# A change to a kernel

A Trainium2 kernel in raw Bass. Each change is traced through the code before it is run; then its result is given, and at the end why.

## The inputs

From the reference program:

~~~python
kernel_name = 'mk_seq_preln_d1_jaxref_r4_a7e169'
~~~

The reference program's inputs, by name, type and shape:

~~~text
L0_attn_x: float32 [4, 512, 512]
L0_attn_w_qkv: float32 [512, 1536]
L0_attn_w_out: float32 [512, 512]
L0_attn_ln_scale: float32 [32]
L0_attn_ln_bias: float32 [32]
L0_ffn_gate_weight: float32 [16, 512]
L0_ffn_expert_bias: float32 [16]
L0_ffn_gate_proj: float32 [16, 256, 512]
L0_ffn_up_proj: float32 [16, 256, 512]
L0_ffn_down_proj: float32 [16, 512, 256]
L0_ffn_shared_gate: float32 [256, 512]
L0_ffn_shared_up: float32 [256, 512]
L0_ffn_shared_down: float32 [512, 256]
~~~

## The kernel

This version passes the check below. Parts that the changes do not touch are left out, as marked.

~~~python
from contextlib import ExitStack
import numpy as np
import concourse.bass as bass
from concourse import mybir
F32 = mybir.dt.float32
F16 = mybir.dt.float16
I32 = mybir.dt.int32
ALU = mybir.AluOpType
ACT = mybir.ActivationFunctionType
AX_X = mybir.AxisListType.X
P = 128
B, N, E = 4, 512, 512
H, D = 16, 32
HG = P // D
NG = H // HG
T = B * N
MB = N // P
EC = E // P
NX, TOPK, NGR, GTOP = 16, 4, 4, 2
GSZ = NX // NGR
FF = 256
FC = FF // P
ROUTE_SCALE = 2.5
EPS = 1e-5
TB = T // P
RT = T * TOPK // P + NX
NT = TB + RT
WC = 32
XW = E + WC
XS, WS = 1024.0, 256.0
HMAX = 4096.0
NC6 = EC + FC
HC = NC6 // 2
PIECE = HC * E // 2
JB = T // P
NCOL = NX * JB
CH = NCOL // P
NEG = 1.0e30
class Tile:
    def __init__(self, r, lo):
        self.r, self.lo, self.par = r, lo, lo % 2
    def at(self, d=0):
        return self.lo + d if self.r is None else self.r * 2 + (self.lo + d)
    def plus(self, d):
        return Tile(self.r, self.lo + d)
    def uses(self, d=0):
        return self.lo // 2 + 1 + d if self.r is None else self.r + (self.lo // 2 + 1 + d)
    def is_(self, n):
        return self.r is None and self.lo == n
    def below(self, n):
        return self.r is None and self.lo < n
    def shared(self):
        return self.lo < TB
def tile_pairs(eng, lo, hi, step):
    with eng.Fori(0, (hi - lo) // 2) as r:
        step(Tile(r, lo))
        step(Tile(r, lo + 1))
def constants():
    c = {}
# ... lines 60 to 71 left out
    c["tie16"] = np.tile((e[None, :] < e[:, None]).reshape(1, NX * NX), (P, 1))
    g = np.arange(NGR)
    c["tie4"] = np.tile((g[None, :] < g[:, None]).reshape(1, NGR * NGR), (P, 1))
    c["iota"] = np.tile(np.arange(NCOL)[None, :], (P, 1))
# ... lines 76 to 82 left out
def build(nc, x, w_qkv, w_out, ln_scale, ln_bias, gate_w, expert_bias, w_experts, cst, out):
    ctx = ExitStack()
    with ctx:
        sb = lambda n, s, d=F32: ctx.enter_context(nc.sbuf_tensor(n, s, d))
        sem = lambda n: ctx.enter_context(nc.semaphore(n))
        x1_dram = nc.dram_tensor("x1_scratch", [TB, P, E], F32, kind="Internal").ap()
        xn_dram = nc.dram_tensor("xn_scratch", [T + P, XW], I32, kind="Internal").ap()
        w16_dram = nc.dram_tensor("w16_scratch", [(NX + 1) * P, 2, NC6, E], F16, kind="Internal").ap()
        EW = EC * 2 * FF
        arena = sb("arena", [P, (NX + 1) * EW])
        EARLY = 5
        SPLIT = 3
# ... lines 95 to 98 left out
        def over(shape):
            n = int(np.prod(shape))
            a = arena[:, top[0]:top[0] + n]
            top[0] += n
            assert top[0] <= (NX + 1) * EW
            return a.rearrange("p (a b) -> p a b", a=shape[0]) if len(shape) == 2 else a
        gu = arena[:].bitcast(F16).rearrange("p (e h c n) -> p e h c n", e=NX + 1, h=2, c=EC)
        wqkv = over([EC, 3 * E])
# ... lines 107 to 112 left out
        C = {k: sb("c_" + k, [P, v.shape[1]]) for k, v in cst.items()}
# ... lines 114 to 122 left out
        seen = sb("seen", [P, MB + 1, NX])
        row_id = sb("row_id", [P, RT], I32)
        expert_id = sb("expert_id", [P, RT], I32)
        oh4 = sb("oh4", [P, MB * TOPK * NX])
        tmp4 = sb("tmp4", [P, MB])
        tile_hot = sb("tile_hot", [P, CH, RT])
        d16, d16i, d2 = sb("d16", [P, 2, NX]), sb("d16i", [P, 2, NX], I32), sb("d2", [P, 3, CH])
        free = sb("free", [P, RT])
        att = ExitStack()
        sa = lambda n, s, d=F32: att.enter_context(nc.sbuf_tensor(n, s, d))
        xin = sa("xin", [P, MB, E])
        vtok = sa("vtok", [P, MB, E])
        qkn = sa("qkn", [P, 2 * E])
        s_p4 = sa("s_p4", [P, 2, HG, N])
        t1, t2 = s_sq[:, 0:2, :].rearrange("p j n -> p (j n)"), s_sq[:, 2:4, :].rearrange("p j n -> p (j n)")
        xn2 = s_p4[:, 0]
        x2T = s_p4[:, 1, 0:2, :].rearrange("p j (c n) -> p j c n", c=EC)
        ra = sa("ra", [P, MB * TOPK, P], F16)
        rb = sa("rb", [P, MB * TOPK, NCOL], F16)
        cmp = rb[:].rearrange("p i n -> p (i n)").bitcast(F32)
        cmp1, cmp2 = cmp[:, 0:MB * NX * NX], cmp[:, MB * NX * NX:2 * MB * NX * NX]
        st = sa("st", [P, MB, 6])
        mv = sa("mv", [P, MB, 2])
        sd = sa("sd", [P, MB])
        hs = sa("hs", [P, 3, 2 * H])
        rec = qkn[:, 0:N]
        xn16 = vtok[:].rearrange("p m e -> p (m e)").bitcast(F16).rearrange("p (m h e) -> p m h e", m=MB, h=2)
        attT = xnT
        sc, bi, mb, rank, ws = (sa(n, [P, MB, NX]) for n in ("sc", "bi", "mb", "rank", "ws"))
        sel = sa("sel", [P, MB, NX])
        gp = sa("gp", [P, 8, MB * NGR * 2])
        ek = sa("ek", [P, MB, TOPK])
        ki = sa("ki", [P, 3, MB * TOPK], I32)
        kf = sa("kf", [P, 2, MB * TOPK])
        tok4 = sa("tok4", [P, MB])
        att.close()
        moe = ExitStack()
        sm = lambda n, s, d=F32: moe.enter_context(nc.sbuf_tensor(n, s, d))
        xg = sm("xg", [P, 2, XW], I32)
        x1r = sm("x1r", [P, 2, E])
        wd = sm("wd", [P, 2, 2, FC, E], F16)
        xgT = sm("xgT", [P, 2, 2 * EC, P], F16)
        sg = sm("sg", [P, 2, FF])
        hh = sm("hh", [P, 2, FF])
        h16 = sm("h16", [P, 2, 2, FF], F16)
        hsc = sm("hsc", [P, 2, 4])
        hT = sm("hT", [P, 2, 2 * FC, P], F16)
        yy = sm("yy", [P, 2, E])
        gidx = sm("gidx", [P, 2], I32)
        sidx = sm("sidx", [P, 1], I32)
        wr = sm("wr", [P, 2])
        moe.close()
        bank = [ctx.enter_context(nc.psum_tensor(f"bank{i}", [P, 512], F32)) for i in range(8)]
        quad = lambda bk: bk[:].rearrange("p (c n) -> p c n", c=4)
        oct16 = lambda bk: bk[:].bitcast(F16).rearrange("p (c n) -> p c n", c=8)
        consts_in, wqkv_in, wout_in, experts_in = map(sem, ("consts_in", "wqkv_in", "wout_in", "experts_in"))
        stage_in = [sem("stage_in0"), sem("stage_in1")]
        halves_out = [sem("halves_out0"), sem("halves_out1")]
        hi_done, lo_done, xhi_done, xn16_ready, up_used = map(sem, (
            "hi_done", "lo_done", "xhi_done", "xn16_ready", "up_used"))
        xin_in, xres_in, x1_out, xn2_out = map(sem, ("xin_in", "xres_in", "x1_out", "xn2_out"))
        memset_done = sem("memset_done")
        var1, std1, xn_ready = sem("var1"), sem("std1"), sem("xn_ready")
        xT_ps, xT_sb, qkv_ps = sem("xT_ps"), sem("xT_sb"), sem("qkv_ps")
        rope_parts, rotated, mean_ready, centred, squares, hvar, hstd, hrstd, qkn_ready = map(sem, (
            "rope_parts", "rotated", "mean_ready", "centred", "squares", "hvar", "hstd", "hrstd", "qkn_ready"))
        v_sb, qkT_ps, qkT_sb = sem("v_sb"), sem("qkT_ps"), sem("qkT_sb")
        scores_ps, sq_done, p4_done, p4_masked, pv_done, att_done = map(sem, (
            "scores_ps", "sq_done", "p4_done", "p4_masked", "pv_done", "att_done"))
        proj_ps, x1_ready, var2, std2, xn2_ready = map(sem, ("proj_ps", "x1_ready", "var2", "std2", "xn2_ready"))
        x2T_ps, x2T_sb, logits_ps, scores_sig, sel_ready, pos_ps, ab_ready, tab_ps = map(sem, (
            "x2T_ps", "x2T_sb", "logits_ps", "scores_sig", "sel_ready", "pos_ps", "ab_ready", "tab_ps"))
        count_ps, tiles_known, ids_ps, ids_ready = map(sem, (
            "count_ps", "tiles_known", "ids_ps", "ids_ready"))
        weights_ready, weights_out, zeros_out, weights_here = map(sem, (
            "weights_ready", "weights_out", "zeros_out", "weights_here"))
        chain = sem("chain")
        xg_in = [sem("xg_in0"), sem("xg_in1")]
        rows_in = [sem("rows_in0"), sem("rows_in1")]
        wd_in = [sem("wd_in0"), sem("wd_in1")]
        added = sem("added")
        gT_ps, gT_sb, gu_ps, silu_done, h_ready, hT_ps, hT_sb, y_ps, y_sb = map(sem, (
            "gT_ps", "gT_sb", "gu_ps", "silu_done", "h_ready", "hT_ps", "hT_sb", "y_ps", "y_sb"))
        x1r_in = [sem("x1r_in0"), sem("x1r_in1")]
        fin_out = [sem("fin_out0"), sem("fin_out1")]
        NCST = len(cst) + 6
        block = ctx.enter_context(nc.Block())
        FIRST = 9
        def all_tiles(eng, step, routing):
            for t in range(FIRST):
                step(Tile(None, t))
                routing(t)
            tile_pairs(eng, FIRST, TB - 1, step)
            for t in range(TB - 1, TB + 3):
                step(Tile(None, t))
            tile_pairs(eng, TB + 3, NT - 1, step)
            step(Tile(None, NT - 1))
        @block.sync
        def _(sp):
            sp.dma_start(xin[:], x[0]).then_inc(xin_in, 16)
            for k, v in cst.items():
                sp.dma_start(C[k][:], v).then_inc(consts_in, 16)
            for j in range(HG):
                if j < 2:
                    sp.dma_start(ln_s[64 * j:64 * j + 64, :], ln_scale[64 * j:64 * j + 64, :]).then_inc(consts_in, 16)
                else:
                    sp.dma_start(ln_b[64 * j - 128:64 * j - 64, :], ln_bias[64 * j - 128:64 * j - 64, :]).then_inc(consts_in, 16)
            sp.dma_start(gwT[:], gate_w).then_inc(consts_in, 16)
            sp.dma_start(ebias[:], expert_bias).then_inc(consts_in, 16)
            sp.dma_start(wqkv, w_qkv).then_inc(wqkv_in, 16)
            sp.dma_start(xres[:], x[0]).then_inc(xres_in, 16)
            sp.dma_start(wout, w_out).then_inc(wout_in, 16)
            sp.wait_ge(memset_done, 1)
            zeros = s_p4[:, 0, 0:2, :].rearrange("p j n -> p (j n)")
            sp.dma_start(xn_dram[T:T + P, :], zeros[:, 0:XW].bitcast(I32)).then_inc(weights_out, 16)
            sp.dma_start(out[T:T + P, :], zeros[:, 0:E]).then_inc(zeros_out, 16)
            def load_half(n):
                if n >= 2:
                    sp.wait_ge(lo_done, 2 * (n - 1))
                e, j = divmod(n, 2)
                sp.dma_start(stage[:, j], w_experts[e][:, j]).then_inc(stage_in[j], 16)
            def store_half(n):
                sp.wait_ge(lo_done, 2 * (n + 1))
                e, j = divmod(n, 2)
                sp.dma_start(w16_dram[e * P:e * P + P, :, HC * j:HC * j + HC, :].rearrange("p h c n -> p h (c n)"),
                             halves[:, j]).then_inc(halves_out[j], 16)
            def load_expert(e):
                sp.dma_start(gu[:, bass.ds(e, 1)].rearrange("p a h c n -> p (a h) (c n)"),
                             w16_dram[bass.ds(e * P, P), :, 0:EC, :].rearrange("p h c n -> p h (c n)")
                             ).then_inc(experts_in, 16)
            def store_weights(b):
                sp.wait_ge(weights_ready, b + 1)
                sp.dma_start(xn_dram[N * b:N * b + N, E:XW].rearrange("(m p) e -> p m e", p=P),
                             wrow[:].bitcast(I32)).then_inc(weights_out, 16)
            NH = 2 * (NX + 1)
            load_half(0)
            load_half(1)
            for b in range(B):
# ... lines 261 to 275 left out
                sp.dma_start(xn_dram[N * b:N * b + N, 0:E].rearrange("(m p) e -> p m e", p=P),
                             xn16.rearrange("p m h e -> p m (h e)").bitcast(I32)).then_inc(xn2_out, 16)
                if b + 1 < B:
                    sp.wait_ge(x1_out, 16 * (b + 1))
                    sp.dma_start(xres[:], x[b + 1]).then_inc(xres_in, 16)
            def load_rows(t):
                k = t.par
                if not t.below(2):
                    sp.wait_ge(gT_ps, t.at(-1))
                sp.dma_start(xg[:, k, 0:E], xn_dram[bass.ds(t.at() * P, P), 0:E]).then_inc(rows_in[k], 16)
            def load_residual(t):
                sp.dma_start(x1r[:, t.par], x1_dram[bass.ds(t.at(), 1)].rearrange("m p e -> p (m e)")
                             ).then_inc(x1r_in[t.par], 16)
            def store_result(t):
                sp.wait_ge(y_sb, t.at(1))
                sp.dma_start(out[bass.ds(t.at() * P, P), :], yy[:, t.par]).then_inc(fin_out[t.par], 16)
            def load_down(t):
                k = t.par
                if not t.below(2):
                    sp.wait_ge(y_ps, t.at(-1))
                e = 0 if t.shared() else sp.value_load(expert_id[0:1, bass.ds(t.at(-TB), 1)], min_val=0, max_val=NX)
                sp.dma_start(wd[:, k].rearrange("p h c n -> p h (c n)"),
                             w16_dram[bass.ds(e * P, P), :, EC:NC6, :].rearrange("p h c n -> p h (c n)")
                             ).then_inc(wd_in[k], 16)
            def shared_step(t):
                if not t.is_(TB - 2):
                    load_rows(t.plus(2))
                if not t.is_(0):
                    store_result(t.plus(-1))
                    load_residual(t.plus(1))
            def shared_and_expert(t):
                shared_step(t)
                load_expert(t.at(EARLY - 1))
# ... lines 309 to 311 left out
            for t in range(2):
                load_rows(Tile(None, t))
                load_down(Tile(None, t))
                load_residual(Tile(None, t))
            for n in range(NH - 2, NH):
                store_half(n)
            shared_step(Tile(None, 0))
            for j in range(2):
                sp.wait_ge(halves_out[j], 16 * (NX + 1))
            LATE = NX + 1 - EARLY
            tile_pairs(sp, 1, 1 + LATE, shared_and_expert)
            store_weights(B - 1)
            for t in range(1 + LATE, TB - 1):
                shared_step(Tile(None, t))
            sp.wait_ge(ids_ready, 1)
            load_down(Tile(None, TB))
            for t in range(TB - 2, TB):
                store_result(Tile(None, t))
            load_down(Tile(None, TB + 1))
            tile_pairs(sp, TB + 2, NT, load_down)
        @block.tensor
        def _(pe):
            pe.wait_ge(consts_in, 16 * NCST)
            pe.wait_ge(memset_done, 1)
            def transposed_rows(b, src, ready, m, done, copied):
                pe.wait_ge(ready, b * MB + (m + 1))
                if m >= 2:
                    pe.wait_ge(copied, b * MB + (m - 1))
                for c in range(EC):
                    mm = pe.transpose(quad(bank[4 + m % 2])[:, c], src[:, m, c * P:c * P + P], ident)
                mm.then_inc(done, 1)
            def qkv(b, m):
                pe.wait_ge(xT_sb, b * MB + (m + 1))
                for w in range(3):
                    if m:
                        pe.wait_ge(*((rope_parts, b * MB + m) if w < 2 else (v_sb, b * MB + m)))
                    for c in range(EC):
                        mm = pe.matmul(bank[w][:], xnT[:, c, m * P:m * P + P], wqkv[:, c, w * E:w * E + E],
                                       start=(c == 0), stop=(c == EC - 1))
                    mm.then_inc(qkv_ps, 1)
            def qk_transposes(b, m):
                pe.wait_ge(qkn_ready, b * MB + (m + 1))
                if m:
                    pe.wait_ge(qkT_sb, b * (2 * MB) + 2 * m)
                for w in range(2):
                    for g in range(NG):
                        mm = pe.transpose(quad(bank[6 + w])[:, g], qkn[:, w * E + g * P:w * E + g * P + P], ident)
                    mm.then_inc(qkT_ps, 1)
            def logits(b, m):
                pe.wait_ge(x2T_sb, b * MB + (m + 1))
                for c in range(EC):
                    mm = pe.matmul(bank[3][:, m * NX:m * NX + NX], x2T[:, m % 2, c, :], gwT[:, c, :],
                                   start=(c == 0), stop=(c == EC - 1))
                if m == MB - 1:
                    mm.then_inc(logits_ps, 1)
            def places(b, bk=bank[4]):
                pe.wait_ge(sel_ready, b + 1)
                for m in range(MB):
                    o = bk[:, m * NX:m * NX + NX]
                    pe.matmul(o, C["before"][:], sel[:, m, :], start=True, stop=False)
                    mm = pe.matmul(o, ones[:], seen[:, m, :], start=False, stop=True)
                mm.then_inc(pos_ps, 1)
            def table(b, bk=bank[5]):
                pe.wait_ge(ab_ready, b + 1)
                for h in range(CH):
                    for i in range(MB * TOPK):
                        mm = pe.matmul(bk[:, h * P:h * P + P], rb[:, i, h * P:h * P + P], ra[:, i, :],
                                       start=(i == 0), stop=(i == MB * TOPK - 1))
                mm.then_inc(tab_ps, 1)
            def sequence(b, before):
# ... lines 382 to 403 left out
                for i in range(NG * MB + 1):
                    if i == 0 and before is not None:
                        pe.wait_ge(scores_sig, b)
                    if i < NG * MB:
                        g, kb = divmod(i, MB)
                        for j in range(HG):
# ... lines 410 to 412 left out
                            pe.matmul(bank[j][:, 0:N - P * kb], kT[r, g, P * kb:P * kb + P], qT[r, g, P * kb:N],
                                      start=True, stop=True).then_inc(scores_ps, 1)
                    if i:
                        g, kb = divmod(i - 1, MB)
                        if kb == 0 and g:
                            pe.wait_ge(att_done, b * NG + g)
                        for j in range(HG):
# ... lines 420 to 422 left out
                            pe.matmul(bank[6][r, P * kb:N], vtok[:, kb, (g * HG + j) * D:(g * HG + j) * D + D], p4,
                                      start=(kb == 0), stop=(kb == MB - 1), skip_group_check=True)
                            mm = pe.matmul(bank[7][r, P * kb:N], ones[:, 0:D], p4,
                                           start=(kb == 0), stop=(kb == MB - 1), skip_group_check=True)
                        mm.then_inc(pv_done, 1)
                    if before is not None:
# ... lines 429 to 447 left out
            def gather_T(t):
                k = t.par
                if t.shared():
                    pe.wait_ge(rows_in[k], t.uses() * 16)
                else:
                    pe.wait_ge(xg_in[k], t.plus(-TB).uses() * 16)
                if not t.below(2):
                    pe.wait_ge(gT_sb, t.at(-1))
                for c in range(2 * EC):
                    mm = pe.transpose(oct16(bank[k])[:, c], xg[:, k, 0:E].bitcast(F16)[:, c * P:c * P + P], ident16[:])
                mm.then_inc(gT_ps, 1)
            def gate_up(t, e, chunks):
                k = t.par
                for c in chunks:
                    for xh, wh in ((0, 0), (0, 1), (1, 0)):
                        w = gu[:, 0, wh, c, :] if e is None else gu[:, bass.ds(e, 1), wh, c, :]
                        mm = pe.matmul(bank[2 + k][:], xgT[:, k, xh * EC + c, :], w,
                                       start=(c == 0 and xh + wh == 0), stop=(c == EC - 1 and xh == 1))
                return mm
            def hidden_T(t):
                k = t.par
                pe.wait_ge(h_ready, t.at(1))
                if not t.below(1):
                    pe.wait_ge(hT_sb, t.at())
                for c in range(2 * FC):
                    mm = pe.transpose(oct16(bank[4])[:, c], h16[:, k, c // FC, (c % FC) * P:(c % FC) * P + P], ident16[:])
                mm.then_inc(hT_ps, 1)
            def down(t):
                k = t.par
                pe.wait_ge(hT_sb, t.at(1))
                pe.wait_ge(wd_in[k], 16 if t.shared() else t.plus(-TB).uses(1) * 16)
                if not t.below(2):
                    pe.wait_ge(y_sb, t.at(-1))
                for c in range(FC):
                    for hh_, wh in ((0, 0), (0, 1), (1, 0)):
                        mm = pe.matmul(bank[5 + k][:], hT[:, k, hh_ * FC + c, :], wd[:, k, wh, c, :],
                                       start=(c == 0 and hh_ + wh == 0), stop=(c == FC - 1 and hh_ == 1))
                mm.then_inc(y_ps, 1)
            def step(t):
                e = None if t.shared() else pe.value_load(expert_id[0:1, bass.ds(t.at(-TB), 1)], min_val=0, max_val=NX)
                if t.is_(TB):
                    pe.wait_ge(experts_in, 16 * (NX + 1))
                if not t.is_(NT - 1):
                    gather_T(t.plus(1))
                pe.wait_ge(gT_sb, t.at(1))
                if not t.below(2):
                    pe.wait_ge(h_ready, t.at(-1))
                gate_up(t, e, range(EC - 1))
                if not t.is_(0):
                    hidden_T(t.plus(-1))
                gate_up(t, e, range(EC - 1, EC)).then_inc(gu_ps, 1)
                if not t.is_(0):
                    down(t.plus(-1))
            def routing(t):
                if t == 2:
# ... lines 503 to 505 left out
                elif t == 6:
                    pe.wait_ge(sel_ready, B + 1)
                    pe.matmul(bank[7][:, 0:NX], ones[:], seen[:, 0, :], start=True, stop=True).then_inc(count_ps, 1)
                elif t == 7:
                    pe.wait_ge(tiles_known, 1)
                    for h in range(CH):
                        pe.matmul(bank[7][:, 0:RT], slot_tab[:, h, :], tile_hot[:, h, :], start=(h == 0), stop=(h == CH - 1))
                    for h in range(CH):
                        mm = pe.matmul(bank[7][:, RT:2 * RT], C["col_id"][:, h * P:h * P + P], tile_hot[:, h, :],
                                       start=(h == 0), stop=(h == CH - 1))
                    mm.then_inc(ids_ps, 1)
                    pe.wait_ge(ids_ready, 1)
            pe.wait_ge(experts_in, 16 * EARLY)
            gather_T(Tile(None, 0))
            all_tiles(pe, step, routing)
            hidden_T(Tile(None, NT - 1))
            down(Tile(None, NT - 1))
        @block.scalar
        def _(act):
            act.wait_ge(consts_in, 16 * NCST)
            act.wait_ge(memset_done, 1)
            def split_hi(j, q):
                a = slice(q * PIECE, q * PIECE + PIECE)
                act.activation(halves[:, j, 0, a], stage[:, j, a], ACT.Copy, scale=WS).then_inc(hi_done, 1)
            def split_next(b, i):
                j, q = i // 2 % 2, i % 2
                if q == 0:
                    act.wait_ge(stage_in[j], b * (16 * MB) + 16 * (i // 4 + 1))
                    if i >= 4 or not isinstance(b, int):
                        act.wait_ge(halves_out[j], b * (16 * MB) + 16 * (i // 4))
                split_hi(j, q)
            def copy_rows(b, m):
                act.wait_ge(x2T_ps, b * MB + (m + 1))
                act.activation(x2T[:, m % 2], quad(bank[4 + m % 2]), ACT.Copy).then_inc(x2T_sb, 1)
            def gate_scores(b):
                act.wait_ge(logits_ps, b + 1)
                act.activation(sc[:].rearrange("p m e -> p (m e)"), bank[3][:, 0:MB * NX], ACT.Sigmoid).then_inc(scores_sig, 1)
            def qkT(b, m):
                for w, dst in enumerate((qT, kT)):
                    act.wait_ge(qkT_ps, b * (2 * MB) + (2 * m + w + 1))
                    act.activation(dst[:, :, m * P:m * P + P], quad(bank[6 + w]), ACT.Identity,
                                   bias=ln_b[:, 0:1], scale=ln_s[:, 0:1]).then_inc(qkT_sb, 1)
            def deviation(n):
                act.wait_ge(var1, n)
                act.activation(sd[:], mv[:, :, 1], ACT.Sqrt, bias=eps[:, 0:1]).then_inc(std1, 1)
# ... lines 551 to 595 left out
            def copy_hidden(t):
                k = t.par
                act.wait_ge(hT_ps, t.at(1))
                if not t.below(2):
                    act.wait_ge(y_ps, t.at(-1))
                act.activation(hT[:, k], oct16(bank[4])[:, 0:2 * FC], ACT.Copy).then_inc(hT_sb, 1)
            def copy_T(t):
                k = t.par
                act.wait_ge(gT_ps, t.at(1))
                if not t.below(2):
                    act.wait_ge(gu_ps, t.at(-1))
                act.activation(xgT[:, k], oct16(bank[k]), ACT.Copy).then_inc(gT_sb, 1)
            def step(t):
                k = t.par
                if not t.is_(NT - 1):
                    copy_T(t.plus(1))
                if not t.is_(0):
                    copy_hidden(t.plus(-1))
                act.wait_ge(gu_ps, t.at(1))
                if not t.below(2):
                    act.wait_ge(up_used, t.at(-1))
                act.activation(sg[:, k], bank[2 + k][:, 0:FF], ACT.Silu, scale=1.0 / (XS * WS)).then_inc(silu_done, 1)
            copy_T(Tile(None, 0))
            all_tiles(act, step, lambda t: None)
            copy_hidden(Tile(None, NT - 1))
        @block.gpsimd
        def _(pool):
            pool.memset(ones[:], 1.0)
            pool.memset(seen[:, 0, :], 0.0)
            pool.memset(slot_tab[:], 0.0)
            pool.memset(wrow[:], 0.0)
            pool.memset(s_p4[:, 0, 0:2, :], 0.0)
            pool.memset(eps[:], EPS)
            pool.drain()
            pool.memset(tile_hot[:], 0.0).then_inc(memset_done, 1)
            pool.wait_ge(consts_in, 16 * NCST)
            heads = lambda a: a.rearrange("p (h d) -> p h d", d=D)
            per_head = lambda a: a.unsqueeze(2).to_broadcast([P, 2 * H, D])
            def sequence(b):
                for m in range(MB):
                    pool.wait_ge(rope_parts, b * MB + (m + 1))
                    pool.tensor_tensor(t1[:], t1[:], t2[:], ALU.add).then_inc(rotated, 1)
                    pool.wait_ge(mean_ready, b * MB + (m + 1))
                    pool.tensor_tensor(heads(t1), heads(t1), per_head(hs[:, 0, :]), ALU.subtract).then_inc(centred, 1)
                    pool.wait_ge(hrstd, b * MB + (m + 1))
                    if m:
                        pool.wait_ge(qkT_ps, b * (2 * MB) + 2 * m)
                    pool.tensor_tensor(heads(qkn[:]), heads(t1), per_head(hs[:, 2, :]), ALU.mult).then_inc(qkn_ready, 1)
                for n in range(NG * MB * HG):
                    pool.wait_ge(p4_done, b * (NG * MB * HG) + (n + 1))
                    d = s_p4[:, (n // HG) % 2, n % HG, 0:P]
                    pool.tensor_tensor(d, d, C["causal"][:], ALU.mult).then_inc(p4_masked, 1)
            sequence(0)
            with pool.Fori(0, B - 1) as r:
                sequence(r + 1)
            def weight(t):
                k = t.par
                pool.wait_ge(gT_ps, t.at(1))
                pool.wait_ge(h_ready, t.at(-1))
                e = pool.value_load(expert_id[0:1, bass.ds(t.at(-TB), 1)], min_val=0, max_val=NX)
                pool.tensor_copy(wr[:, k:k + 1], xg[:, k, E:XW].bitcast(F32)[:, bass.ds(e, 1)]
                                 ).then_inc(weights_here, 1)
            def gather(t):
                k = t.par
                pool.wait_ge(gT_ps, t.at(-1))
                pool.tensor_copy(gidx[:, k:k + 1], row_id[:, bass.ds(t.at(-TB), 1)])
                pool.drain()
                pool.indirect_dma_start(out=xg[:, k], out_offset=None, in_=xn_dram,
                                        in_offset=bass.IndirectOffsetOnAxis(ap=gidx[:, k:k + 1], axis=0)
                                        ).then_inc(xg_in[k], 16)
            def scatter(t):
                pool.wait_ge(y_sb, t.at(1))
                if not t.is_(TB):
                    pool.wait_ge(added, t.at(-TB) * 16)
                pool.tensor_copy(sidx[:], row_id[:, bass.ds(t.at(-TB), 1)])
                pool.drain()
                pool.indirect_dma_start(out=out, out_offset=bass.IndirectOffsetOnAxis(ap=sidx[:], axis=0),
                                        in_=yy[:, t.par], in_offset=None, compute_op=ALU.add).then_inc(added, 16)
            def step(t):
                weight(t.plus(-2))
                gather(t)
                scatter(t.plus(-4))
            pool.wait_ge(ids_ready, 1)
            pool.wait_ge(xn2_out, 16 * B)
            pool.wait_ge(weights_out, 16 * (B + 1))
            for t in range(TB, TB + 4):
                if t >= TB + 2:
                    weight(Tile(None, t - 2))
                gather(Tile(None, t))
            for k in range(2):
                pool.wait_ge(fin_out[k], 16 * TB // 2)
            pool.wait_ge(zeros_out, 16)
            for t in range(TB + 4, TB + 6):
                step(Tile(None, t))
            tile_pairs(pool, TB + 6, NT, step)
            for t in range(NT, NT + 2):
                weight(Tile(None, t - 2))
                scatter(Tile(None, t - 4))
            for t in range(NT, NT + 2):
                scatter(Tile(None, t - 2))
            pool.wait_ge(added, 16 * RT)
        @block.vector
        def _(dve):
            dve.wait_ge(consts_in, 16 * NCST)
            dve.wait_ge(memset_done, 1)
            heads = lambda a: a.rearrange("p (h d) -> p h d", d=D)
            def norm_stats(m, src, last):
                dve.bn_stats(st[:, m, :], src[:, m, :])
                if last is not None:
                    dve.drain()
                    for k in range(MB):
                        i = dve.bn_aggr(mv[:, k, :], st[:, k, :])
                    i.then_inc(last, 1)
            def normed(dst, src, ready):
                dve.reciprocal(sd[:], sd[:])
                dve.drain()
                for m in range(MB):
                    dve.tensor_scalar(dst[:, m, :], src[:, m, :], mv[:, m, 0:1], sd[:, m:m + 1],
                                      ALU.subtract, ALU.mult).then_inc(ready, 1)
            def split_lo(j, q):
                a = slice(q * PIECE, q * PIECE + PIECE)
                dve.scalar_tensor_tensor(out=halves[:, j, 1, a], in0=stage[:, j, a], scalar=WS, in1=halves[:, j, 0, a],
                                         op0=ALU.mult, op1=ALU.subtract).then_inc(lo_done, 1)
            dve.tensor_copy(ident16[:], C["ident16"][:]).then_inc(chain, 1)
            fl = lambda a: a.rearrange("p m e -> p (m e)")
            n1, n2 = MB * NGR, MB * NGR * 2
            oh = oh4[:].rearrange("p (m k e) -> p m k e", m=MB, k=TOPK)
            row = lambda a: a.unsqueeze(2).to_broadcast([P, MB, TOPK, NX])
            member = lambda a: a.unsqueeze(2).to_broadcast([P, n1, GSZ])
            groups = lambda a: fl(a).rearrange("p (g s) -> p g s", s=GSZ)
            def compare(val, n):
                q = "p (m e f) -> p m e f"
                c1 = cmp1[:, 0:MB * n * n].rearrange(q, m=MB, e=n)
                c2 = cmp2[:, 0:MB * n * n].rearrange(q, m=MB, e=n)
                f = val.unsqueeze(2).to_broadcast([P, MB, n, n])
                e = val.unsqueeze(3).to_broadcast([P, MB, n, n])
                dve.tensor_tensor(c1, f, e, ALU.is_gt)
                dve.tensor_tensor(c2, f, e, ALU.is_equal)
                dve.drain()
            def ranks(dst, n, tie):
                q = "p (m e f) -> p m e f"
                c1 = cmp1[:, 0:MB * n * n].rearrange(q, m=MB, e=n)
                c2 = cmp2[:, 0:MB * n * n].rearrange(q, m=MB, e=n)
                dve.tensor_tensor(c2, c2, tie.rearrange("p (e f) -> p e f", e=n).unsqueeze(1).to_broadcast(
                    [P, MB, n, n]), ALU.mult)
                dve.drain()
                dve.tensor_tensor(c1, c1, c2, ALU.add)
                dve.drain()
                dve.tensor_reduce(dst, c1, AX_X, ALU.add)
                dve.drain()
            def group_sums(b):
                dve.tensor_copy(tok4[:], C["token"][:, bass.ds(b * MB, MB)])
                dve.wait_ge(scores_sig, b + 1)
                dve.tensor_tensor(bi[:], sc[:], ebias[:].unsqueeze(1).to_broadcast([P, MB, NX]), ALU.add)
                dve.drain()
                pr = fl(bi[:]).rearrange("p (g two) -> p g two", two=2)
# ... lines 752 to 761 left out
                dve.drain()
                dve.tensor_tensor(gp[:, 6, 0:n1], gp[:, 2, 0:n1], gp[:, 5, 0:n1], ALU.add)
                dve.drain()
            def group_choice():
                gs = gp[:, 6, 0:n1].rearrange("p (m g) -> p m g", m=MB)
                compare(gs, NGR)
                ranks(gp[:, 7, 0:n1].rearrange("p (m g) -> p m g", m=MB), NGR, C["tie4"][:])
                dve.tensor_scalar(gp[:, 5, 0:n1], gp[:, 7, 0:n1], float(GTOP), None, ALU.is_lt)
                dve.drain()
                dve.tensor_scalar(gp[:, 4, 0:n1], gp[:, 5, 0:n1], NEG, -NEG, ALU.mult, ALU.add)
                dve.tensor_tensor(groups(mb[:]), groups(bi[:]), member(gp[:, 5, 0:n1]), ALU.mult)
                dve.drain()
                dve.tensor_tensor(groups(mb[:]), groups(mb[:]), member(gp[:, 4, 0:n1]), ALU.add)
                dve.drain()
            def expert_choice():
                ranks(rank[:], NX, C["tie16"][:])
                dve.tensor_scalar(sel[:], rank[:], float(TOPK), None, ALU.is_lt)
                dve.drain()
                for m in range(MB):
                    i = dve.tensor_tensor(seen[:, m + 1, :], seen[:, m, :], sel[:, m, :], ALU.add)
                    if m == MB - 1:
                        i.then_inc(sel_ready, 1)
                    dve.drain()
            def choice_weights(b):
                dve.tensor_tensor(ws[:], sc[:], sel[:], ALU.mult)
                dve.drain()
                dve.tensor_reduce(tmp4[:, 0:MB], ws[:], AX_X, ALU.add)
                dve.drain()
                dve.tensor_scalar(tmp4[:, 0:MB], tmp4[:, 0:MB], 1e-20, None, ALU.add)
                dve.drain()
                dve.reciprocal(tmp4[:, 0:MB], tmp4[:, 0:MB])
# ... lines 793 to 801 left out
            def chosen(dst, val):
                c1 = cmp1[:, 0:MB * TOPK * NX].rearrange("p (m k e) -> p m k e", m=MB, k=TOPK)
                dve.tensor_tensor(c1, oh, val, ALU.mult)
                dve.drain()
                dve.tensor_reduce(dst, c1, AX_X, ALU.add)
                dve.drain()
            def choice_values():
                chosen(ek[:], C["iota"][:, 0:NX].unsqueeze(1).unsqueeze(1).to_broadcast([P, MB, TOPK, NX]))
            def choice_places(b, bk=bank[4]):
# ... lines 811 to 822 left out
                dve.scalar_tensor_tensor(out=kf[:, 1, :], in0=ek[:].rearrange("p m k -> p (m k)"), scalar=float(JB),
                                         in1=kf[:, 1, :], op0=ALU.mult, op1=ALU.add)
                dve.drain()
            def place_rows(m):
                for i in range(m * TOPK, m * TOPK + TOPK):
                    dve.tensor_scalar(ra[:, i, :], C["iota"][:, 0:P], kf[:, 0, i:i + 1], None, ALU.is_equal)
                    k = dve.tensor_scalar(rb[:, i, :], C["iota"][:], kf[:, 1, i:i + 1], tok4[:, i // TOPK:i // TOPK + 1],
                                          ALU.is_equal, ALU.mult)
                if m == MB - 1:
                    k.then_inc(ab_ready, 1)
            def add_table(b, bk=bank[5]):
                dve.wait_ge(tab_ps, b + 1)
                dve.tensor_tensor(slot_tab[:].rearrange("p h r -> p (h r)"), slot_tab[:].rearrange("p h r -> p (h r)"),
                                  bk[:, 0:NCOL], ALU.add)
            def first_norm_stats(n):
                dve.wait_ge(xin_in, n * 16)
                for m in range(MB):
                    norm_stats(m, xin, var1 if m == MB - 1 else None)
            def first_norm(n):
                dve.wait_ge(std1, n)
                normed(xin, xin, xn_ready)
            def finish(b, g):
                dve.wait_ge(pv_done, b * (NG * MB) + (g * MB + MB))
                dve.reciprocal(rec, bank[7][:])
                dve.drain()
                dve.tensor_tensor(attT[:, g, :], bank[6][:], rec, ALU.mult).then_inc(att_done, 1)
            def sequence(b, before):
                for m in range(MB):
# ... lines 851 to 862 left out
                    dve.wait_ge(rotated, b * MB + (m + 1))
                    dve.tensor_reduce(hs[:, 0, :], heads(t1), AX_X, ALU.add)
                    dve.drain()
                    dve.tensor_scalar(hs[:, 0, :], hs[:, 0, :], 1.0 / D, None, ALU.mult).then_inc(mean_ready, 1)
                    dve.wait_ge(squares, b * MB + (m + 1))
                    dve.tensor_reduce(hs[:, 0, :], heads(t2), AX_X, ALU.add).then_inc(hvar, 1)
                    dve.wait_ge(hstd, b * MB + (m + 1))
                    dve.reciprocal(hs[:, 2, :], hs[:, 1, :]).then_inc(hrstd, 1)
# ... lines 871 to 907 left out
                for m in range(MB):
                    dve.wait_ge(proj_ps, b * MB + (m + 1))
                    dve.tensor_tensor(xres[:, m, :], xres[:, m, :], bank[m][:], ALU.add).then_inc(x1_ready, 1)
                dve.drain()
                for m in range(MB):
                    norm_stats(m, xres, var2 if m == MB - 1 else None)
                dve.wait_ge(std2, b + 1)
                normed(xn2, xres, xn2_ready)
# ... lines 916 to 932 left out
            def find_tiles():
                dve.wait_ge(count_ps, 1)
                nt, base = d16[:, 0, :], d16[:, 1, :]
                dve.tensor_scalar(nt, bank[7][:, 0:NX], float(P - 1), None, ALU.add)
                dve.drain()
                dve.tensor_copy(d16i[:, 0, :], nt)
# ... lines 939 to 946 left out
                dve.drain()
                dve.tensor_reduce(base, big.rearrange("p (e f) -> p e f", e=NX), AX_X, ALU.add)
                dve.drain()
                hot = C["col_onehot"][:].rearrange("p (h e) -> p h e", h=CH)
                for i, v in enumerate((base, nt)):
                    o = oh4[:, i * CH * NX:(i + 1) * CH * NX].rearrange("p (h e) -> p h e", h=CH)
                    dve.tensor_tensor(o, hot, v.unsqueeze(1).to_broadcast([P, CH, NX]), ALU.mult)
                    dve.drain()
                    dve.tensor_reduce(d2[:, i, :], o, AX_X, ALU.add)
                dve.drain()
                dve.tensor_tensor(d2[:, 2, :], C["col_piece"][:], d2[:, 1, :], ALU.is_lt)
                dve.tensor_tensor(d2[:, 0, :], d2[:, 0, :], C["col_piece"][:], ALU.add)
                dve.drain()
                dve.scalar_tensor_tensor(out=d2[:, 0, :], in0=d2[:, 0, :], scalar=1.0, in1=d2[:, 2, :], op0=ALU.add, op1=ALU.mult)
                dve.drain()
                dve.tensor_scalar(d2[:, 0, :], d2[:, 0, :], -1.0, None, ALU.add)
                dve.drain()
                for h in range(CH):
                    k = dve.tensor_scalar(tile_hot[:, h, :], C["iota"][:, 0:RT], d2[:, 0, h:h + 1], None, ALU.is_equal)
                k.then_inc(tiles_known, 1)
            def find_rows():
                dve.wait_ge(ids_ps, 1)
                dve.tensor_scalar(free[:], bank[7][:, 0:RT], 0.0, C["free_row"][:, 0:1], ALU.is_equal, ALU.mult)
                dve.drain()
                dve.scalar_tensor_tensor(out=free[:], in0=bank[7][:, 0:RT], scalar=-1.0, in1=free[:],
                                         op0=ALU.add, op1=ALU.add)
                dve.tensor_copy(expert_id[:], bank[7][:, RT:2 * RT])
                dve.drain()
                dve.tensor_copy(row_id[:], free[:]).then_inc(ids_ready, 1)
            def routing(t):
                b = B - 1
# ... lines 978 to 996 left out
            def hidden(t):
                k = t.par
                h, mx = hh[:, k], hsc[:, k, 0:1]
                dve.wait_ge(silu_done, t.at(1))
                dve.tensor_tensor(h, sg[:, k], bank[2 + k][:, FF:2 * FF], ALU.mult).then_inc(up_used, 1)
                dve.drain()
                dve.tensor_reduce(mx, h, AX_X, ALU.max, apply_absolute_value=True)
                dve.drain()
                dve.tensor_scalar(hsc[:, k, 1:2], mx, 1e-30, 1.0 / HMAX, ALU.max, ALU.mult)
# ... lines 1006 to 1008 left out
                if t.shared():
                    dve.tensor_scalar(hsc[:, k, 3:4], hsc[:, k, 1:2], back, None, ALU.mult)
                else:
                    dve.wait_ge(weights_here, t.at(1 - TB))
                    dve.tensor_scalar(hsc[:, k, 3:4], hsc[:, k, 1:2], back, wr[:, k:k + 1], ALU.mult, ALU.mult)
                dve.drain()
                if not t.below(2):
                    dve.wait_ge(hT_ps, t.at(-1))
                dve.tensor_scalar(h16[:, k, 0], h, hsc[:, k, 2:3], None, ALU.mult)
# ... lines 1018 to 1020 left out
            def output(t):
                k = t.par
                if t.shared():
                    dve.wait_ge(x1r_in[k], t.uses() * 16)
                    if not t.below(2):
                        dve.wait_ge(fin_out[k], t.uses(-1) * 16)
                    dve.wait_ge(y_ps, t.at(1))
                    dve.scalar_tensor_tensor(out=yy[:, k], in0=bank[5 + k][:], scalar=hsc[:, k, 3:4], in1=x1r[:, k],
                                             op0=ALU.mult, op1=ALU.add).then_inc(y_sb, 1)
                    return
                if t.below(TB + 2):
                    dve.wait_ge(fin_out[k], 16 * TB // 2)
                else:
                    dve.wait_ge(added, t.at(-TB - 1) * 16)
                dve.wait_ge(y_ps, t.at(1))
                dve.tensor_scalar(yy[:, k], bank[5 + k][:], hsc[:, k, 3:4], None, ALU.mult).then_inc(y_sb, 1)
            def step(t):
                hidden(t)
                if not t.is_(0):
                    output(t.plus(-1))
            all_tiles(dve, step, routing)
            output(Tile(None, NT - 1))
def kernel(**inputs):
    import concourse.bacc as bacc
# ... lines 1045 to 1053 left out
    arrays = {
# ... lines 1055 to 1057 left out
        "ln_scale": put(np.tile(a["attn_ln_scale"], HG)[:, None]),
        "ln_bias": put(np.tile(a["attn_ln_bias"], HG)[:, None]),
        "gate_w": put(a["ffn_gate_weight"].T.reshape(EC, P, NX).transpose(1, 0, 2)),
        "expert_bias": put(np.tile(a["ffn_expert_bias"][None, :], (P, 1))),
        "w_experts": put(chunks.reshape(NX + 1, P, 2, HC * E)),
    }
    consts = constants()
    nc = bacc.Bacc("TRN2", target_bir_lowering=False, num_devices=1)
    dram = lambda n, v: nc.dram_tensor(n, v.shape, F32, kind="ExternalInput").ap()
    aps = {k: dram(k, v) for k, v in arrays.items()}
    cst = {k: dram("const_" + k, v) for k, v in consts.items()}
    out = nc.dram_tensor("out", (T + P, E), F32, kind="ExternalOutput").ap()
# ... lines 1070 to 1074 left out
~~~

## The check

Each version is built for the chip and then run in the instruction-level simulator with its race detector on. The run must end, and the outputs must be finite and agree with the reference within bounds. A version can fail by a data race, a semaphore race, a deadlock, NaN or inf, wrong values, a read of memory that it has not written, or a refusal by the build. The simulator fills memory that was never written with NaN and refuses most reads of bytes that still belong to an earlier tile.

## Change 1, to the kernel above

~~~diff
--- before.py
+++ after.py
@@ -169,7 +169,7 @@
         hT = sm("hT", [P, 2, 2 * FC, P], F16)
         yy = sm("yy", [P, 2, E])
         gidx = sm("gidx", [P, 2], I32)
-        sidx = sm("sidx", [P, 1], I32)
+        sidx = sm("sidx", [P, 2], I32)
         wr = sm("wr", [P, 2])
         moe.close()
         bank = [ctx.enter_context(nc.psum_tensor(f"bank{i}", [P, 512], F32)) for i in range(8)]
@@ -196,6 +196,7 @@
             "count_ps", "tiles_known", "ids_ps", "ids_ready"))
         weights_ready, weights_out, zeros_out, weights_here = map(sem, (
             "weights_ready", "weights_out", "zeros_out", "weights_here"))
+        numbers = sem("numbers")
         chain = sem("chain")
         xg_in = [sem("xg_in0"), sem("xg_in1")]
         rows_in = [sem("rows_in0"), sem("rows_in1")]
@@ -655,44 +656,76 @@
                 e = pool.value_load(expert_id[0:1, bass.ds(t.at(-TB), 1)], min_val=0, max_val=NX)
                 pool.tensor_copy(wr[:, k:k + 1], xg[:, k, E:XW].bitcast(F32)[:, bass.ds(e, 1)]
                                  ).then_inc(weights_here, 1)
+            def gather_numbers(t):
+                if not t.below(TB + 2):
+                    pool.wait_ge(xg_in[t.par], t.plus(-TB - 2).uses() * 16)
+                pool.tensor_copy(gidx[:, t.par:t.par + 1], row_id[:, bass.ds(t.at(-TB), 1)]).then_inc(numbers, 1)
+            def scatter_numbers(t):
+                pool.tensor_copy(sidx[:, t.par:t.par + 1], row_id[:, bass.ds(t.at(-TB), 1)]).then_inc(numbers, 1)
             def gather(t):
                 k = t.par
-                pool.wait_ge(gT_ps, t.at(-1))
-                pool.tensor_copy(gidx[:, k:k + 1], row_id[:, bass.ds(t.at(-TB), 1)])
-                pool.drain()
                 pool.indirect_dma_start(out=xg[:, k], out_offset=None, in_=xn_dram,
                                         in_offset=bass.IndirectOffsetOnAxis(ap=gidx[:, k:k + 1], axis=0)
                                         ).then_inc(xg_in[k], 16)
             def scatter(t):
-                pool.wait_ge(y_sb, t.at(1))
-                if not t.is_(TB):
-                    pool.wait_ge(added, t.at(-TB) * 16)
-                pool.tensor_copy(sidx[:], row_id[:, bass.ds(t.at(-TB), 1)])
-                pool.drain()
-                pool.indirect_dma_start(out=out, out_offset=bass.IndirectOffsetOnAxis(ap=sidx[:], axis=0),
-                                        in_=yy[:, t.par], in_offset=None, compute_op=ALU.add).then_inc(added, 16)
+                k = t.par
+                pool.indirect_dma_start(out=out, out_offset=bass.IndirectOffsetOnAxis(ap=sidx[:, k:k + 1], axis=0),
+                                        in_=yy[:, k], in_offset=None, compute_op=ALU.add).then_inc(added, 16)
             def step(t):
+                pool.wait_ge(numbers, t.at(-TB - 1) * 2)
                 weight(t.plus(-2))
                 gather(t)
+                if not t.is_(NT - 1):
+                    gather_numbers(t.plus(1))
+                pool.wait_ge(y_sb, t.at(-3))
+                pool.wait_ge(added, t.at(-4 - TB) * 16)
+                scatter_numbers(t.plus(-3))
                 scatter(t.plus(-4))
             pool.wait_ge(ids_ready, 1)
+            gather_numbers(Tile(None, TB))
             pool.wait_ge(xn2_out, 16 * B)
             pool.wait_ge(weights_out, 16 * (B + 1))
-            for t in range(TB, TB + 4):
-                if t >= TB + 2:
-                    weight(Tile(None, t - 2))
+            pool.wait_ge(gT_ps, TB - 1)
+            pool.wait_ge(numbers, 1)
+            gather_numbers(Tile(None, TB + 1))
+            gather(Tile(None, TB))
+            pool.wait_ge(gT_ps, TB)
+            pool.wait_ge(numbers, 2)
+            scatter_numbers(Tile(None, TB))
+            gather(Tile(None, TB + 1))
+            for t in range(TB + 2, TB + 4):
+                gather_numbers(Tile(None, t))
+                pool.wait_ge(numbers, t - TB + 2)
+                weight(Tile(None, t - 2))
                 gather(Tile(None, t))
+            gather_numbers(Tile(None, TB + 4))
             for k in range(2):
                 pool.wait_ge(fin_out[k], 16 * TB // 2)
             pool.wait_ge(zeros_out, 16)
-            for t in range(TB + 4, TB + 6):
-                step(Tile(None, t))
-            tile_pairs(pool, TB + 6, NT, step)
-            for t in range(NT, NT + 2):
-                weight(Tile(None, t - 2))
-                scatter(Tile(None, t - 4))
-            for t in range(NT, NT + 2):
-                scatter(Tile(None, t - 2))
+            t = Tile(None, TB + 4)
+            pool.wait_ge(numbers, 6)
+            weight(t.plus(-2))
+            gather(t)
+            gather_numbers(t.plus(1))
+            pool.wait_ge(y_sb, t.at(-3))
+            scatter_numbers(t.plus(-3))
+            scatter(t.plus(-4))
+            step(Tile(None, TB + 5))
+            tile_pairs(pool, TB + 6, NT - 2, step)
+            step(Tile(None, NT - 2))
+            step(Tile(None, NT - 1))
+            for t in range(NT, NT + 4):
+                t = Tile(None, t)
+                if t.below(NT + 2):
+                    weight(t.plus(-2))
+                pool.wait_ge(y_sb, t.at(-3))
+                pool.wait_ge(added, t.at(-4 - TB) * 16)
+                pool.wait_ge(numbers, RT + t.at(-3 - TB))
+                if t.below(NT + 3):
+                    scatter_numbers(t.plus(-3))
+                else:
+                    gather_numbers(t.plus(-4))
+                scatter(t.plus(-4))
             pool.wait_ge(added, 16 * RT)
         @block.vector
         def _(dve):
~~~

### Trace

1. The diff, hunk by hunk.
- Hunk 1: `sidx` grows from [P, 1] to [P, 2] I32, one column per parity.
- Hunk 2: a new semaphore `numbers`.
- Hunk 3a: new `gather_numbers` (waits `xg_in`, copies `row_id` into `gidx[:, par]`, increments `numbers`) and `scatter_numbers` (copies into `sidx[:, par]`, increments `numbers`).
- Hunk 3b: `gather` loses its `gT_ps` wait, copy and drain. `scatter` loses its `y_sb` and `added` waits, copy and drain.
- Hunk 3c: `step`, the prologue, the loop bounds and the tail are rewritten with waits on `numbers`, `y_sb`, `added`, `gT_ps`.

2. Constants: TB = 16, RT = 64 + 16 = 80, NT = 96. Below u = t − TB. G(u) is a gather copy, S(u) a scatter copy. `sidx` grows by 4 bytes per partition. The `moe` buffers lie over the `att` buffers; the first new write follows `wait_ge(ids_ready, 1)`, and `find_rows` depends on the tile loop, whose `load_rows` came after the attention phase. The copies keep the dtypes and engine they had.

3. Counting `numbers` in the prologue, in program order: G0 = 1, G1 = 2, S0 = 3, G2 = 4, G3 = 5, G4 = 6, G5 = 7, S1 = 8.
- `gather(TB)` follows `wait numbers 1`, and G1 is issued only after that wait, so 1 means G0.
- `gather(TB+1)` follows wait 2, placed before S0.
- u = 2 waits `t - TB + 2` = 4, u = 3 waits 5, u = 4 waits 6.
Each wait equals the total issued so far, so no other increment can meet it.

4. `step`: the wait is `t.at(-TB - 1) * 2` = 2(u − 1). At u = 5 that is 8, the total. Each step adds G(u+1) and S(u−3): u = 6 waits 10, u = 40 waits 78, u = 79 waits 156. The wait covers G(u) for `gather(t)` and S(u−4) for `scatter(t.plus(-4))`, both issued one step earlier. The in-line step u = 4 scatters tile 0, whose S0 = 3 lies under wait 6. `tile_pairs(pool, 22, 94)` runs 36 pairs, t = 22..93, then 94 and 95 in line. Inside the loop `is_` is false since `r` is set, which is right as t + 1 ≤ 94.

5. Tail. Step u = 79 skips G and adds S76: total 157. The wait is `RT + t.at(-3 - TB)` = 80 + u − 3.
- u = 80: 157, covers S76, adds S77 = 158.
- u = 81: 158, adds S78. u = 82: 159, adds S79 = 160.
- u = 83: 160, covers S79, then `gather_numbers(t.plus(-4))` repeats G79 as increment 161.
Does that last copy race? Tile 95, parity 1: it waits `xg_in[1]` for `t.plus(-18).uses() * 16` = (77 // 2 + 1) · 16 = 624, which is gather 77. The last reader of `gidx[:, 1]` is gather 79, which brings the count to 640. That wait alone is one short. However `weight(Tile 95)` ran at u = 81 with `wait_ge(gT_ps, t.at(1))` = 96, and `gather_T(95)` waited `xg_in[1]` ≥ `t.plus(-TB).uses() * 16` = 640. The copy is ordered behind gather 79 through PE. The earlier write G79 lies under wait 156.

6. Overwriting `gidx`. G(u+1) replaces the column read by gather(u−1). In the loop, Tile(r, 23) gives `plus(-18)` lo = 5, uses = r + 3; at r = 0 that is 48: gathers 1, 3, 5 on parity 1, with gather 5 the last reader. Tile(r, 24): lo = 6, uses = r + 4 = 64 at r = 0, gathers 0, 2, 4, 6. Prologue G2 waits `xg_in[0]` 16, G3 `xg_in[1]` 16, G4 32, G5 32. At each wait only that many gathers of the parity are issued, so the full count means all landed.

7. Overwriting `sidx`. S(u−3) has the parity of scatter(u−5). Before it stands `wait_ge(added, (u − 4) * 16)`, all scatters 0..u−5. At u = 5 that is 16, at u = 83 it is 79 · 16. S0 and S1 are first writes of their columns. Scatter(u−4) reads the other column. The same wait keeps one accumulating DMA in flight, as the Trainium skill page "DMA: Bandwidth & Descriptors" requires for accumulates to the same bytes. `y_sb ≥ t − 3` is the old `t.at(1)` for tile t − 4. The `fin_out` and `zeros_out` waits still precede the first scatter. The final wait 16 · 80 matches scatters 0, 1..75, 76..79.

8. The removed `gT_ps` wait. The old gather(t) waited `gT_ps ≥ t − 1`. `weight(t.plus(-2))` waits `gT_ps ≥ (t − 2) + 1`, the same value, ahead of `gather(t)`. For TB and TB+1 the explicit waits 15 and 16 replace it. PE's reads of `xg[:, k]` stay ordered.

9. The removed drain had a second duty. `weight(t−2)` ends with `pool.tensor_copy(wr[:, k:k + 1], xg[:, k, E:XW]...)`, a read of `xg[:, k]` with k the parity of t. `gather(t)` writes `out=xg[:, k]`, the full XW width including `E:XW`. The old order was weight copy, index copy, `pool.drain()`, DMA. The new order is:
`wait_ge(numbers, ...)`, `weight(t.plus(-2))`, `gather(t)`.
Does anything show the copy complete before the DMA writes? The `numbers` wait precedes the copy. The waits inside `weight` precede it as well. The copy increments `weights_here`, but Pool never waits on it; only DVE does, in `hidden`, and Pool sees `h_ready` for that tile only two steps later. No drain remains. The Trainium skill page "GPSIMD Engine Reference" says that completion of a Pool instruction gates only what waits on its semaphore and does not hold back the next Pool instruction. The descriptors come from two Q7 cores and the write comes from the DMA engines. The read and the write are unordered.

10. First occurrence: prologue t = 18, `weight(Tile 16)` reads `xg[:, 0, 512 + e]`, and `gather(Tile 18)` follows at once. It recurs for every t up to 95. DMA latency probably keeps the values right in practice, but no semaphore or drain orders the pair.

11. Deadlock. G(u+1) waits on a gather already issued. G2 waits for gather 0 only. Scatter(u−4) needs `y_sb` for tile u − 4, which needs `output`'s wait for scatter(u−6) and `hidden(u−3)`, whose weight was issued one step before; both are already issued. All `numbers` waits are met by earlier copies. No cycle appears. Parts of `hidden` and `routing` are left out and carry no part of this argument.

12. Weighing: counts, indices and both index columns close. The one open access is the write-after-read on `xg[:, k, E:XW]` between the weight copy and the gather, present on every schedule from tile 18. The race detector should report it as a data race; a pass would need the DMA to be counted as ordered behind the prior Pool copy.

Verdict before the run: it fails with a data race (chance of passing: 22 in 100).

### Result

The version failed with a data race.

~~~text
RaceCondition: Single-core race (core 0)
WRITE(xg) without proper synchronization with prior op READ(xg) which is Pool instruction #323, but this WRITE is only synchronized with Pool instructions through #322. The current op is SDMA packets on SWDGE queue 0 (qPoolDynamic) engines 0,1,2,3,4,5,6,7,8,9,10,11,12,13,14,15 (#2 on engine 0).
Prior Instruction I-4339 :  PL TensorCopy out=[dt.float32@wr_set:[[2, 128], [1, 1]]] in=[dt.float32@xg_set:R[Pool_tmp_4344][[1088, 128], [1, 1]]]  update:S[weights_here]++1
Current Instruction I-4348 :  PL DMACopy out=[dt.int32@xg_set:[[1088, 128], [1, 544]]] in=[dt.int32@xn_scratch_set:[[544, 2176], [1, 544]], dt.int32@gidx_set:[[2, 128], [1, 1]], R[Pool_last_index_4346]] queue=qPoolDynamic mode=Copy oob_is_err=True cce_op=AluOpType.bypass single_packet=False ant_dge_precooked=False  update:S[xg_in0]+=16
~~~

## Trying a fix

Steps 9 and 10 found it. Pool instruction #323 is the copy in `weight` reading `xg`; the gather DMA, synchronized through #322, misses it by one. Waiting on `weights_here` inside `weight` orders every copy before the following gather and before the next weight copy, tail included.

~~~diff
--- before.py
+++ after.py
@@ -657,4 +657,5 @@
                 pool.tensor_copy(wr[:, k:k + 1], xg[:, k, E:XW].bitcast(F32)[:, bass.ds(e, 1)]
                                  ).then_inc(weights_here, 1)
+                pool.wait_ge(weights_here, t.at(1 - TB))
             def gather_numbers(t):
                 if not t.below(TB + 2):
~~~

Tile 16 needs count 1 and tile 95 needs count 80, each exactly the copies issued so far, so the wait proves the read of `xg` complete and cannot block on later work. The early index copies remain. No buffer or semaphore is added. The remaining risk is a second race hidden behind this first one, in the index columns, the `numbers` counts or the rewritten tail; the recount in the trace closes those. Chance of passing: 88 in 100.

The patched version passed the check.

The pass confirms that a wait on `weights_here` after the copy closes the race and that the check finds no other fault in the patched version, which was not run on a chip. The patch cures the fault and keeps the early index copies. Pool gives up the overlap of each copy with what it issues next. The last two weights have no gather behind them. The new waits also order the copies for tiles 93, 94 and 95, which the drains in `gather` and `scatter` did before the change.

## Why change 1 failed

The message and the kernel before the change give the rule: program order alone does not put a Pool-issued DMA behind an earlier Pool compute instruction; a wait that covers it, or a `drain`, must stand between. Before the change, `pool.drain()` in `gather` did this for the `wr` copy too, though it stood there next to the index copy.

On a chip a lost race in the failing version would put another row's weight in `wr`. Whether the DMA can land that early is not run.

The trace in hindsight. Steps 9 and 10 decided it, and both hold on the ordering. The `numbers` counts (8, 156, 157 to 161) and the `xg_in` values (48, 64, 624, 640) recount correctly. The first result settles step 12's doubt: the DMA is not counted as ordered behind the prior Pool copy. Step 10's "DMA latency probably keeps the values right" was a guess. Step 12 closed the counts without looking at `weights_here` in the tail: there the `numbers` wait comes after `weight` and covers only copies issued before it, so no wait or drain that it names orders the copy for tile 94 after that for tile 93, or the copy for tile 95 after that for tile 94. The patch orders them, so its pass does not show whether that gap was a fault. Step 2's ordering behind the attention phase rested partly on left-out `routing` lines. The failing run likely stopped before the last `gidx` copy of step 5; the patched version ran it and the whole tail, and its pass agrees with steps 5 and 11.

To carry over. When a `drain` before a Pool-issued DMA is replaced by a counting semaphore, list every earlier Pool instruction that the drain covered and whose bytes the DMA also touches, reads of the DMA's destination included. Check that something still orders each before the DMA: another drain, or a wait that its completion, or that of a later Pool compute instruction, must precede, directly or through another engine.
